# A change to a kernel

A Trainium2 kernel in raw Bass. Each change is traced through the code before it is run; then its result is given, and at the end why.

## The inputs

The reference program's inputs, by name, type and shape:

~~~text
x: float32 [8, 1024, 256]
adj: int32 [8, 1024, 1024]
L0_gnn_W: float32 [256, 256]
L0_gnn_a: float32 [512, 1]
L1_gnn_attn_w: float32 [3, 512]
L1_gnn_attn_b: float32 [3]
L1_gnn_W1: float32 [3, 256, 1024]
L1_gnn_b1: float32 [3, 1024]
L1_gnn_W2: float32 [3, 1024, 256]
L1_gnn_b2: float32 [3, 256]
L1_gnn_g1: float32 [3, 256]
L1_gnn_beta1: float32 [3, 256]
L1_gnn_g2: float32 [3, 256]
L1_gnn_beta2: float32 [3, 256]
L2_gnn_W_fc: float32 [32, 256]
L2_gnn_W_attn: float32 [1, 64]
L3_gnn_W: float32 [256, 256]
L3_gnn_a: float32 [512, 1]
~~~

## The kernel

This version passes the check below. Parts that the changes do not touch are left out, as marked.

~~~python
from contextlib import ExitStack
import concourse.bass as bass
from concourse import mybir
ALU = mybir.AluOpType
ACT = mybir.ActivationFunctionType
F32 = mybir.dt.float32
F16 = mybir.dt.float16
BF16 = mybir.dt.bfloat16
FP8 = mybir.dt.float8e4
I32 = mybir.dt.int32
U8 = mybir.dt.uint8
P = 128
BIG = float(2.0 ** 100)
ONE8 = 56.0
TINY = float(2.0 ** -60)
WSCALE = 64.0
EPS = 1e-5
SLOPE = 0.2
TILES = 16
RING = 4
LAYERS = 3
ROUNDS = [[("att", 0)]] + [[("att", l + 1), ("ffn", l)] for l in range(LAYERS)] + [[("att", 4)], [("att", 5)]]
SLOTS = [(g, passes) for passes in ROUNDS for g in range(2)]
PASSES = [(g, kind, i) for g, passes in SLOTS for kind, i in passes]
ALL_TILES = TILES * len(PASSES)
NEXT = 2
SIGNALS = {
    "mask_made": ("D", {"mask": 1}), "maskT_ps": ("P", {"maskT": 2}), "maskT_made": ("A", {"maskT": 2}),
    "diag_made": ("D", {"diag": 1}),
    "tr_ps": ("P", {"tr": 2}), "tr_hi": ("A", {"tr": 2}), "tr_lo": ("D", {"tr": 2}),
    "wh_ps": ("P", {"proj": 1}), "wh_hi": ("A", {"proj": 1}), "wh_lo": ("D", {"proj": 1}),
    "mean_ps": ("P", {"mean": 1}), "mean_hi": ("A", {"mean": 1}), "mean_lo": ("D", {"mean": 1}),
    "r_hi": ("A", {"right": 1}), "r_lo": ("G", {"right": 1}),
    "sp_made": ("D", {"split": 1}), "rows_ps": ("P", {"rows": 1}), "rows_made": ("A", {"rows": 1}),
    "t_ps": ("P", {"t": 1}), "t_made": ("A", {"t": 1}), "s8_ps": ("P", {"s8": 1}), "s8_made": ("A", {"s8": 1}),
    "spr_made": ("D", {"row_term": 1}), "rr_ps": ("P", {"rr": 2}), "rr_made": ("A", {"rr": 2}),
    "acc_free": ("D", {"take": 4}), "elu_min": ("D", {"clip": 1}), "r3_made": ("D", {"scale": 1}),
    "elu_exp": ("A", {"elu": 1}), "hb_made": ("G", {"b2": 1}),
    "l3_copy": ("A", {"l3": 4}), "var_made": ("D", {"stats": 1}), "rstd_made": ("G", {"norm": 1}), "ln_made": ("D", {"norm": 1}),
}
def norm_steps(name, g, half, d, extra):
    return [(("stats", g, name, half), {"D": d}), (("norm", g, name, half), {"G": d, "D": d + extra})]
# ... lines 43 to 46 left out
        for half in range(2):
# ... lines 48 to 56 left out
def score_steps(g, a, where):
    t = []
    for half in range(2):
        w = where[half]
        t.append((("split", g, a, half), {"D": w["split"]}))
        t.append((("rows", g, a, half), {"P": w["rows"][0], "A": w["rows"][1]}))
        if a < 5:
            t.append((("t", g, a, half), {"P": w["t"][0], "A": w["t"][1]}))
        t.append((("s8", g, a, half), {"P": w["t"][0], "A": w["t"][1]}))
        for d, cs in w["max"]:
            t.append((("max", g, a, half, cs), {"D": d}))
    t.append((("row_term", g, a), {"D": where["term"]}))
    if a in (0, 4):
        t.append((("mean", g, a), {"P": where["mean"], "A": where["mean"] + 3, "D": where["mean"] + 3}))
    t.append((("rr", g, a), {"P": where["rr"][0], "A": where["rr"][1]}))
    return t
def background(k):
    fast = len(SLOTS[k][1]) == 1
    if k == 0:
        g, p, a = 1, None, 0
    elif k < len(SLOTS) - 1:
        g, p, a = SLOTS[k - 1][0], SLOTS[k - 1][1][-1], (k - 1) // 2 + 1
    else:
        g, p, a = 0, ("att", 5), 0
    t = finish_steps(g, p, fast) if p else []
    if k == len(SLOTS) - 1:
        g = NEXT
    if a == 0:
        if g == 1:
            t += [(("mask", g, c), {"D": c}) for c in range(8)]
        t += [(("maskT", g, c), {"P": c + 1, "A": c + 4}) for c in range(8)]
        s = 0
        t += [(("tr", g, 0, half), {"P": 2 * half + 1 + s, "A": 2 * half + 4 + s, "D": 2 * half + 4 + s}) for half in range(2)]
        at_ = [4 + s, 4 + s, 5 + s, 5 + s, 7, 7, 8, 8]
        t += [(("proj", g, 0, c), {"P": at_[c], "A": at_[c] + 3, "D": at_[c] + 3}) for c in range(8)]
        t += score_steps(g, 0, FAST_PROJECTED)
    elif a == 5:
        t += [(("tr", g, 5, 0), {"P": 1, "A": 4, "D": 4}), (("tr", g, 5, 1), {"P": 5, "A": 8, "D": 8})]
        at_ = [3, 3, 4, 4, 7, 7, 8, 8]
        t += [(("proj", g, 5, c), {"P": at_[c], "A": at_[c] + 3, "D": at_[c] + 3}) for c in range(8)]
        t += score_steps(g, 5, FAST_PROJECTED)
    else:
        late = 7 if (p == ("ffn", LAYERS - 1)) else 6
        if fast:
            t += [(("cols", g, a, 0), {"D": 0}), (("right", g, a, 0), {"A": 1, "G": 4}),
                  (("cols", g, a, 1), {"D": late}), (("right", g, a, 1), {"A": late + 2, "G": late + 3})]
        else:
            t += [(("cols", g, a, 0), {"D": 14}), (("right", g, a, 0), {"A": 17, "G": 20}),
                  (("cols", g, a, 1), {"D": 16}), (("right", g, a, 1), {"A": 18, "G": 21})]
        if a == 1:
            t.append((("diag", g), {"D": 1 if fast else 17}))
        t += score_steps(g, a, FAST if fast else SLOW)
    if k == 7:
        t += [(("mask", NEXT, c), {"D": (23, 24, 25, 27, 28, 29, 30, 31)[c]}) for c in range(8)]
    return t
FAST = {0: {"split": 1, "rows": (1, 4), "t": (3, 6), "max": [(7, (0, 1, 2, 3)), (8, (4, 5, 6, 7))]},
        1: {"split": 7, "rows": (7, 10), "t": (9, 12), "max": [(12, (0, 1, 2)), (13, (3, 4, 5)), (14, (6, 7))]},
        "term": 14, "mean": 10, "rr": (13, 15)}
FAST_PROJECTED = {0: {"split": 8, "rows": (7, 10), "t": (8, 11), "max": [(11, (0, 1, 2, 3)), (12, (4, 5, 6, 7))]},
                  1: {"split": 11, "rows": (10, 12), "t": (11, 13), "max": [(13, (0, 1, 2, 3)), (14, (4, 5, 6, 7))]},
                  "term": 14, "mean": 12, "rr": (13, 15)}
SLOW = {0: {"split": 15, "rows": (14, 17), "t": (16, 19), "max": [(22, (0, 1, 2, 3, 4, 5, 6, 7))]},
        1: {"split": 16, "rows": (15, 18), "t": (17, 20), "max": [(23, (0, 1, 2, 3)), (24, (4, 5, 6, 7))]},
        "term": 25, "mean": 21, "rr": (24, 26)}
def foreground(k):
    g, passes = SLOTS[k]
    if passes == [("att", 5)]:
        return [(("scale", g, j), {"D": min(2 * j + 2, TILES - 1)}) for j in range(8)]
    i = passes[0][1]
    if len(passes) == 1:
        return [(("take", g, "att", i, 0), {"D": 10}), (("clip", g, i, 0), {"D": 10}), (("elu", g, i, 0), {"A": 11, "D": 12})] + norm_steps(f"att{i}", g, 0, 12, 2)
    l = passes[1][1]
    t = []
    for half, d in ((0, 10), (1, 18)):
        t.append((("take", g, "att", i, half), {"D": d}))
        t += norm_steps(f"att{i}", g, half, d, 2)
    t += [(("tr", g, ("ffn", l), 0), {"P": 12, "A": 15, "D": 15}), (("tr", g, ("ffn", l), 1), {"P": 18, "A": 21, "D": 21})]
    t += [(("b2", g, l, 0), {"G": 18}), (("b2", g, l, 1), {"G": 22}), (("take", g, "ffn", l, 0), {"D": 26})]
    t += norm_steps(f"ffn{l}", g, 0, 26, 1)
    if l == LAYERS - 1:
        t += [(("outer", g, 0), {"D": 27})] + norm_steps("outer", g, 0, 27, 2)
    return t
def timetable(engine, in_loop):
    if not in_loop:
        steps = [x for c in range(8) for x in (("mask", NEXT, c), ("maskT", NEXT, c))]
        for half in range(2):
            steps += [("tr", NEXT, 0, half)] + [("proj", NEXT, 0, c) for c in range(4 * half, 4 * half + 4)]
        steps += [x for half in range(2) for x in (("split", NEXT, 0, half), ("rows", NEXT, 0, half), ("t", NEXT, 0, half),
                                                   ("s8", NEXT, 0, half), ("max", NEXT, 0, half, tuple(range(8))))]
        steps += [("row_term", NEXT, 0), ("mean", NEXT, 0), ("rr", NEXT, 0)]
        parts = {"mask": "D", "maskT": "PA", "tr": "PAD", "proj": "PAD", "split": "D", "rows": "PA", "t": "PA", "s8": "PA",
                 "max": "D", "row_term": "D", "mean": "PAD", "rr": "PA"}
        return [(0, s) for s in steps if engine in parts[s[0]]]
    table, start = [], 0
    for k, (g, passes) in enumerate(SLOTS):
        table += [(start + at_[engine], s) for s, at_ in foreground(k) + background(k) if engine in at_]
        start += TILES * len(passes)
    table += [(start + at_[engine], s) for s, at_ in finish_steps(1, ("att", 5), False) if engine in at_]
    return sorted(table, key=lambda entry: entry[0])
def pass_index(g, kind, i):
    return PASSES.index((g, kind, i))
def begin_place(T):
    g, kind, i = PASSES[T // TILES]
    n = T % TILES
    if T < 3:
        return 0
    if kind == "ffn":
        return T - 3 if n > 3 else {0: T - 1, 1: T - 2, 2: T - 2, 3: T - 2}[n]
    first = T - n - (2 if len(SLOTS[slot_of(T - n - 1)][1]) == 1 else 3)
    return max(T - (4 if i == 5 else 3), first)
def slot_of(T):
    start = 0
    for k, (_, passes) in enumerate(SLOTS):
        start += TILES * len(passes)
        if T < start:
            return k
    raise ValueError(T)
def build(nc, x, adj, W0, a0, attn_w, attn_b, W1, b1, W2, b2, g1, beta1, g2, beta2, W_fc, W_attn, W3, a3, out):
    B, N, D = x.shape
    NC, DC, HALF = N // P, D // P, N // 2
    HC = NC // 2
    L, H = b1.shape
    KC = H // P
    OUT = W_fc.shape[0]
    R = D + 2
    assert (NC, HC * P, KC, L, B % 2) == (8, HALF, 8, LAYERS, 0)
    ctx = ExitStack()
    with ctx:
        def sb(name, shape, dt):
            return ctx.enter_context(nc.sbuf_tensor(name, shape, dt))
# ... lines 187 to 204 left out
        w_split = nc.dram_tensor("w_split", [L, 4, P, DC * H], F16, kind="Internal").ap()
        def pair(name, shape, dt):
            return [sb(f"{name}{g}", shape, dt) for g in range(2)]
        x_cur, x_in = pair("x_cur", [P, NC, D], F32), pair("x_in", [P, NC, D], F32)
        rh, rl = pair("rh", [P, NC, R], F16), pair("rl", [P, NC, R], F16)
        mask = pair("mask", [P, NC * N], FP8)
# ... lines 211 to 214 left out
        st = pair("st", [P, 2, NC], F32)
# ... lines 216 to 232 left out
        rows = sb("rows", [6, N], BF16)
# ... lines 234 to 242 left out
        acc = ctx.enter_context(nc.psum_tensor("acc", [P, 4, 512], F32))
        vu = ctx.enter_context(nc.psum_tensor("vu", [P, 2, 512], F32))
        misc = ctx.enter_context(nc.psum_tensor("misc", [P, 2, 512], F32))
        misc_flat = misc[:, :, :].rearrange("p a b -> p (a b)")
        def u8(m):
            return m[:, :].bitcast(U8)
        def diag_parts(m):
            n = (NC - 1) * (N + P)
            return [(m[:, 0:n].rearrange("p (c k) -> p c k", k=N + P)[:, :, 0:P], slice(0, NC - 1)),
                    (m[:, n:n + P].rearrange("p (c k) -> p c k", c=1), slice(NC - 1, NC))]
        def nodes(m, half):
            return m[:, half * HC:(half + 1) * HC, :]
        def flat(m):
            return m.rearrange("p c d -> p (c d)")
        s_load, s_dve, s_pool, s_pe, s_wload, s_wdone, s_wsave_0, s_wsave_1 = (
            ctx.enter_context(nc.semaphore(f"setup_{n}")) for n in ("load", "dve", "pool", "pe", "wload", "wdone", "wsave_0", "wsave_1"))
        s_wsave = (s_wsave_0, s_wsave_1)
        NW = 2 * L + 2
        stage = flat(x_in[0][:, :, :])
        def store(sp_, w):
            k = 0 if w < 2 + L else 2
            sp_.dma_start(w_split[(w - 2) % L, k:k + 2].rearrange("k p n -> p k n"),
                          wbuf[:, 2 * (w % 2):2 * (w % 2) + 2, :]).then_inc(s_wsave[w % 2], 16)
        with nc.Block() as block:
# ... lines 267 to 300 left out
            def _(pool):
                pool.memset(ident_f[:, :], 0.0).then_inc(s_pool, 1)
                pool.wait_ge(s_pool, 1)
                pool.affine_select(out=ident_f[:, :], in_=ident_f[:, :], compare_op=ALU.not_equal, fill=1.0,
                                   base=0, pattern=[[-1, P]], channel_multiplier=1).then_inc(s_pool, 1)
            @block.vector
            def _(dve):
                n = [0]
                def link(ins):
                    n[0] += 1
                    ins.then_inc(s_dve, 1)
                    dve.wait_ge(s_dve, n[0])
# ... lines 313 to 338 left out
                for w in range(NW):
                    dve.wait_ge(s_wload, 16 * (w + 1))
                    if w < 2:
# ... lines 342 to 354 left out
                        dve.scalar_tensor_tensor(out=wgl[:, w, :, 0:D], in0=src, scalar=WSCALE,
                                                 in1=wgh[:, w, :, 0:D], op0=ALU.mult, op1=ALU.subtract).then_inc(s_wdone, 1)
                    else:
                        if w >= 4:
# ... lines 359 to 361 left out
                        dve.scalar_tensor_tensor(out=lo, in0=stage, scalar=WSCALE, in1=hi,
                                                 op0=ALU.mult, op1=ALU.subtract).then_inc(s_wdone, 1)
                dve.wait_ge(s_pe, 1)
                dve.tensor_copy(score_v[:, L, :, :], acc[:, 0:2, 0:D])
            @block.tensor
            def _(pe):
                pe.wait_ge(s_dve, 3)
                for k in range(2):
                    last = pe.matmul(acc[:, k, 0:D], e1[0:OUT, 1 + k, 0:P], e2[0:OUT, 0, :], start=True, stop=True)
                last.then_inc(s_pe, 1)
# ... lines 372 to 375 left out
        sems = [ctx.enter_context(nc.semaphore(n)) for n in names]
# ... lines 377 to 381 left out
        def clear_semaphores():
            nc.sync.sem_clear(range(sems[0].num, sems[-1].num + 1))
            nc.all_engine_barrier()
        def emit(in_loop, pair_no, next_pair):
            tables = {e: timetable(e, in_loop) for e in "DAPG"}
            def at(sem, *step):
                engine, signals = SIGNALS[sem.name]
                value = 0
                for _, s in tables[engine]:
                    value += signals.get(s[0], 0)
                    if s == step:
                        return value
                raise KeyError(step)
            def chunk_free(q, c):
                g, kind, i = PASSES[q]
                if (kind, i) == ("att", 5):
                    return l3_copy, at(l3_copy, "l3", g) - 3 + c
                return acc_free, at(acc_free, "take", g, kind, i, 1) - 3 + c
            score_tiles = [T for T in range(ALL_TILES) if PASSES[T // TILES][1] == "att"]
            def run(engine, tile, step):
                table = list(tables[engine])
                for T in range(ALL_TILES if in_loop else 0):
                    tile(T, *PASSES[T // TILES], T % TILES)
                    while table and table[0][0] <= T:
                        step(*table.pop(0)[1])
                for _, s in table:
                    step(*s)
            def where(a, n):
                return (n // 2, n % 2) if a == 5 else (n % NC, n // NC)
            def prepared(g, a):
                return g == 0 and a == 0
            with nc.Block() as block:
                @block.sync
                def _(sp_):
                    def load_adj(g, b):
                        for c in range(NC):
                            e = at(mask_made, "mask", g, c)
                            if e > 2:
                                sp_.wait_ge(mask_made, e - 2)
                            sp_.dma_start(adj_sb[:, c % 2, :], adj[b, c * P:(c + 1) * P, :]).then_inc(adj_loaded[c % 2], 16)
                    def load_x(g, b):
                        sp_.dma_start(x_in[g % 2][:, :, :], x[b].rearrange("(c p) d -> p c d", p=P)).then_inc(x_loaded, 16)
                    def store_graph(g, b):
                        for half in range(2):
                            sp_.wait_ge(ln_made, at(ln_made, "norm", g, "att5", half))
                            sp_.dma_start(out[b, half * HALF:(half + 1) * HALF, :].rearrange("(c p) d -> p c d", p=P),
                                          nodes(x_cur[g], half)).then_inc(stored, 16)
                    if not in_loop:
                        load_x(NEXT, 0)
                        load_adj(NEXT, 0)
                        return
                    load_x(1, 2 * pair_no + 1)
                    load_adj(1, 2 * pair_no + 1)
                    for l in range(L):
                        if l >= 1:
                            sp_.wait_ge(tile_done, TILES * (pass_index(1, "ffn", l - 1) + 1))
                        for k in range(4):
                            sp_.dma_start(wbuf[:, k, :], w_split[l, k]).then_inc(w_loaded, 16)
                    load_adj(NEXT, 2 * next_pair)
                    sp_.wait_ge(r3_made, at(r3_made, "scale", 0, NC - 1))
                    sp_.wait_ge(x_loaded, 16)
                    load_x(NEXT, 2 * next_pair)
                    store_graph(0, 2 * pair_no)
                    store_graph(1, 2 * pair_no + 1)
                    sp_.wait_ge(stored, 64)
                @block.tensor
                def _(pe):
                    held = {0: None, 1: None}
                    def take_misc(bank, sem, value):
                        if held[bank]:
                            pe.wait_ge(*held[bank])
                        held[bank] = (sem, value)
                    def transpose_mask(g, c):
                        pe.wait_ge(mask_made, at(mask_made, "mask", g, c))
                        for b in range(2):
                            take_misc(b, maskT_made, at(maskT_made, "maskT", g, c) - 1 + b)
                            for j in range(HC):
                                col = c * N + (b * HC + j) * P
                                last = pe.matmul(misc[:, b, j * P:(j + 1) * P], mask[g % 2][:, col:col + P], ident_b[:, :],
                                                 start=True, stop=True)
                            last.then_inc(maskT_ps, 1)
                    def transpose_half(g, what, half):
                        if what == 0:
                            pe.wait_ge(x_loaded, 32 if in_loop and g == NEXT else 16)
                        elif what == 5:
                            pe.wait_ge(ln_made, at(ln_made, "norm", g, "att4", half))
                        else:
                            pe.wait_ge(ln_made, at(ln_made, "norm", g, f"att{what[1] + 1}", half))
                        src = (x_in if what == 0 else x_cur)[g % 2]
                        for fc in range(DC):
                            take_misc(fc, tr_lo, at(tr_lo, "tr", g, what, half) - 1 + fc)
                            for c in range(HC):
                                last = pe.transpose(misc[:, fc, c * P:(c + 1) * P],
                                                    src[:, half * HC + c, fc * P:(fc + 1) * P], ident_f[:, :])
                            last.then_inc(tr_ps, 1)
                    def project(g, a, c):
                        pe.wait_ge(tr_lo, at(tr_lo, "tr", g, a, c // HC))
                        take_misc(c % 2, wh_lo, at(wh_lo, "proj", g, a, c))
                        w = 0 if a == 0 else 1
                        for fc in range(DC):
                            for i, (y, wt) in enumerate([(yTh, wgh), (yTh, wgl), (yTl, wgh)]):
                                last = pe.matmul(misc[:, c % 2, 0:R], y[:, fc, c * P:(c + 1) * P], wt[:, w, fc, :],
                                                 start=(fc == 0 and i == 0), stop=(fc == DC - 1 and i == 2))
                        last.then_inc(wh_ps, 1)
                    def mean_of_r(g, a):
                        if a == 0:
                            pe.wait_ge(wh_lo, at(wh_lo, "proj", g, a, NC - 1))
                        else:
                            pe.wait_ge(r_hi, at(r_hi, "right", g, a, 1))
                            pe.wait_ge(r_lo, at(r_lo, "right", g, a, 1))
                        take_misc(0, mean_lo, at(mean_lo, "mean", g, a))
                        for c in range(NC):
                            for m in (rh, rl):
                                last = pe.matmul(misc[0:4, 0, 0:R], mean_w[:, :], m[g % 2][:, c, :],
                                                 start=(c == 0 and m is rh), stop=(c == NC - 1 and m is rl))
                        last.then_inc(mean_ps, 1)
                    def rows_of(g, a, half):
                        pe.wait_ge(sp_made, at(sp_made, "split", g, a, half))
                        take_misc(half, rows_made, at(rows_made, "rows", g, a, half))
                        for c in range(HC):
                            last = pe.matmul(misc[0:6, half, c * P:(c + 1) * P], sp[:, half * HC + c, :], ident_b[:, :],
                                             start=True, stop=True)
                        last.then_inc(rows_ps, 1)
                    def spread(name, g, a, half, pick, bank, done, made):
                        pe.wait_ge(rows_made, at(rows_made, "rows", g, a, half))
                        take_misc(bank, made, at(made, name, g, a, half))
                        pe.matmul(misc[:, bank, :], pick[:, :], rows[:, half * HALF:(half + 1) * HALF],
                                  start=True, stop=True).then_inc(done, 1)
                    def row_term(g, a):
                        pe.wait_ge(spr_made, at(spr_made, "row_term", g, a))
                        for b in range(2):
                            take_misc(b, rr_made, at(rr_made, "rr", g, a) - 1 + b)
                            for c in range(HC):
                                last = pe.matmul(misc[0:4, b, c * P:(c + 1) * P], spr[:, b * HC + c, :], ident_b[:, :],
                                                 start=True, stop=True)
                            last.then_inc(rr_ps, 1)
                    def step(name, g, *rest):
                        if name == "maskT":
                            transpose_mask(g, *rest)
                        if name == "tr":
                            transpose_half(g, *rest)
                        if name == "proj":
                            project(g, *rest)
                        if name == "mean":
                            mean_of_r(g, *rest)
                        if name == "rows":
                            rows_of(g, *rest)
                        if name == "t":
                            spread(name, g, *rest, pick_t, rest[1], t_ps, t_made)
                        if name == "s8":
                            spread(name, g, *rest, pick_s, 1 - rest[1], s8_ps, s8_made)
                        if name == "rr":
                            row_term(g, *rest)
                    def wait_bank(T):
                        if T >= 2:
                            if T - 2 in score_tiles:
                                pe.wait_ge(x_made, score_tiles.index(T - 2) + 1)
                            else:
                                pe.wait_ge(p_made, 2 * (T - 1))
                    def score_base(T, g, a, n):
                        j, half = where(a, n)
                        if not prepared(g, a):
                            if n == 0:
                                pe.wait_ge(rr_made, at(rr_made, "rr", g, a) - 1)
                                if a == 0:
                                    pe.wait_ge(maskT_made, at(maskT_made, "maskT", g, NC - 1))
                                if a == 1:
                                    pe.wait_ge(diag_made, at(diag_made, "diag", g))
                            if half == 1 and j == 0:
                                pe.wait_ge(rr_made, at(rr_made, "rr", g, a))
                        wait_bank(T)
                        pe.matmul(vu[:, T % 2, :], ident_big[:, :], maskT[g][:, j * N + half * HALF:j * N + (half + 1) * HALF],
# ... lines 554 to 559 left out
                    def wait_accumulator(T, half, c):
                        q = T // TILES
                        if half == 1:
                            pe.wait_ge(acc_free, at(acc_free, "take", *PASSES[q], 0) - 3 + c)
                        elif q > 0:
                            pe.wait_ge(*chunk_free(q - 1, c))
                    def aggregate(T, g, a, n):
                        j, half = where(a, n)
                        s = T % RING
                        if n == 0 and not prepared(g, a):
                            if a == 0:
                                pe.wait_ge(wh_lo, at(wh_lo, "proj", g, a, NC - 1))
                            else:
                                pe.wait_ge(r_hi, at(r_hi, "right", g, a, 1))
# ... lines 574 to 585 left out
                        if j == NC - 1 and a in (0, 4):
                            if half == 0 and not prepared(g, a):
                                pe.wait_ge(mean_lo, at(mean_lo, "mean", g, a))
                            for c in range(HC):
                                e_row = rowr[g][:, half * HALF + c * P:half * HALF + (c + 1) * P]
# ... lines 591 to 593 left out
                    def aggregate_columns(T, g, n):
                        j, half = where(5, n)
                        s = T % RING
                        if half == 0:
                            pe.wait_ge(r3_made, at(r3_made, "scale", g, j))
                        pe.wait_ge(pl_made, T + 1)
                        for c in range(HC):
# ... lines 601 to 603 left out
                            dst = acc[:, ic // 2, (ic % 2) * D:(ic % 2 + 1) * D]
                            for i, (p, r) in enumerate([(ph, rh), (ph, rl), (pl, rh)]):
                                last = pe.matmul(dst, p[:, s, c * P:(c + 1) * P], r[g][:, j, 0:D],
                                                 start=(j == 0 and i == 0 and ic % 2 == 0),
# ... lines 608 to 638 left out
                    def tile(T, g, kind, i, n):
                        while begun[0] < ALL_TILES and begin_place(begun[0]) <= T:
                            B_ = begun[0]
                            bg, bkind, bi = PASSES[B_ // TILES]
                            (score_base if bkind == "att" else hidden)(B_, bg, bi, B_ % TILES)
                            begun[0] += 1
                        if kind == "ffn":
                            contract(T, n)
                        elif i == 5:
                            aggregate_columns(T, g, n)
                        else:
                            aggregate(T, g, i, n)
                    run("P", tile, step)
                @block.scalar
                def _(act):
                    def step(name, g, *rest):
                        G = g % 2
                        if name == "maskT":
                            c, = rest
                            for b in range(2):
                                act.wait_ge(maskT_ps, at(maskT_ps, "maskT", g, c) - 1 + b)
                                act.activation(u8(maskT[G]).rearrange("p (j n) -> p j n", j=NC)[:, b * HC:(b + 1) * HC, c * P:(c + 1) * P],
                                               misc[:, b, :].rearrange("p (j n) -> p j n", j=HC),
                                               ACT.Copy, scale=ONE8).then_inc(maskT_made, 1)
                        if name == "tr":
                            what, half = rest
                            for fc in range(DC):
                                act.wait_ge(tr_ps, at(tr_ps, "tr", g, what, half) - 1 + fc)
                                act.activation(yTh[:, fc, half * HALF:(half + 1) * HALF], misc[:, fc, :], ACT.Copy).then_inc(tr_hi, 1)
                        if name == "proj":
                            a, c = rest
                            act.wait_ge(wh_ps, at(wh_ps, "proj", g, a, c))
                            dst = rh[G][:, c, 0:D] if a == 0 else x_in[G][:, c, :]
                            act.activation(dst, misc[:, c % 2, 0:D], ACT.Copy, scale=1.0 / WSCALE).then_inc(wh_hi, 1)
                        if name == "right":
                            a, half = rest
                            src, norm = {1: (x_in, "att0"), 2: (x_cur, "ffn0"), 3: (x_cur, "ffn1"), 4: (x_cur, "outer")}[a]
                            act.wait_ge(ln_made, at(ln_made, "norm", g, norm, half))
                            act.activation(rh[G][:, half * HC:(half + 1) * HC, 0:D], nodes(src[G], half), ACT.Copy).then_inc(r_hi, 1)
                        if name == "rows":
                            a, half = rest
                            act.wait_ge(rows_ps, at(rows_ps, "rows", g, a, half))
                            act.activation(rows[:, half * HALF:(half + 1) * HALF], misc[0:6, half, :], ACT.Copy).then_inc(rows_made, 1)
                        if name == "t":
                            a, half = rest
                            act.wait_ge(t_ps, at(t_ps, "t", g, a, half))
                            act.activation(t_row[:, half * HALF:(half + 1) * HALF], misc[:, half, :], ACT.Copy, scale=TINY).then_inc(t_made, 1)
                        if name == "s8":
                            a, half = rest
                            hs = slice(half * HALF, (half + 1) * HALF)
                            act.wait_ge(s8_ps, at(s8_ps, "s8", g, a, half))
                            if a == 5:
                                act.activation(t_row[:, hs], misc[:, 1 - half, :], ACT.Copy, scale=TINY)
                            act.activation(s8_row[G][:, hs], misc[:, 1 - half, :], ACT.Copy).then_inc(s8_made, 1)
                        if name == "mean":
                            act.wait_ge(mean_ps, at(mean_ps, "mean", g, *rest))
                            act.activation(mnh[G][:, :], misc[0:4, 0, 0:R], ACT.Copy).then_inc(mean_hi, 1)
                        if name == "rr":
                            for b in range(2):
                                act.wait_ge(rr_ps, at(rr_ps, "rr", g, *rest) - 1 + b)
                                act.activation(rowr[G][:, b * HALF:(b + 1) * HALF], misc[0:4, b, :], ACT.Copy).then_inc(rr_made, 1)
                        if name == "elu":
                            act.wait_ge(elu_min, at(elu_min, "clip", g, *rest))
                            act.activation(e2[:, :, :], e2[:, :, :], ACT.Exp).then_inc(elu_exp, 1)
                        if name == "l3":
                            act.wait_ge(tile_done, TILES * (pass_index(g, "att", 5) + 1))
                            for b in range(4):
                                e = (e1, e2)[b // 2]
                                act.activation(flat(e[:, 2 * (b % 2):2 * (b % 2) + 2, :]), acc[:, b, :], ACT.Copy).then_inc(l3_copy, 1)
                    def tile(T, g, kind, a, n):
                        s = T % RING
                        if T >= RING:
                            act.wait_ge(tile_done, T - RING + 1)
                        if kind == "att":
                            A = score_tiles.index(T)
                            act.wait_ge(x_made, A + 1)
                            if a < 5:
                                t_j = st[g][:, 1, n % NC:n % NC + 1]
                                act.activation(p32[:, s, :], xt[:, A % RING, :], ACT.Exp, bias=t_j).then_inc(p_made, 1)
                                act.activation(ph[:, s, :], xt[:, A % RING, :], ACT.Exp, bias=t_j).then_inc(p_made, 1)
                            else:
                                j, half = n // 2, n % 2
                                bias, scale = cbias[g][:, j:j + 1], keep[g][:, j:j + 1]
                                act.activation(p32[:, s, :], xt[:, A % RING, :], ACT.Exp, bias=bias, scale=scale,
                                               accum_out=csum[g][:, j, half:half + 1]).then_inc(p_made, 1)
                                act.activation(ph[:, s, :], xt[:, A % RING, :], ACT.Exp, bias=bias, scale=scale).then_inc(p_made, 1)
                        else:
                            act.wait_ge(v_ps, T + 1)
                            bias = b1c[:, a, n % KC:n % KC + 1]
                            act.activation(p32[:, s, :], vu[:, T % 2, :], ACT.Gelu, bias=bias, scale=1.0 / WSCALE).then_inc(p_made, 1)
                            act.activation(ph[:, s, :], vu[:, T % 2, :], ACT.Gelu, bias=bias, scale=1.0 / WSCALE).then_inc(p_made, 1)
                    run("A", tile, step)
                @block.gpsimd
                def _(pool):
                    def step(name, g, *rest):
# ... lines 734 to 738 left out
                        if name == "right":
                            a = rest[0]
                            pool.wait_ge(r_hi, at(r_hi, "right", g, a, half))
                            pool.tensor_tensor(rl[g][:, cs, 0:D], nodes((x_in if a == 1 else x_cur)[g], half),
                                               rh[g][:, cs, 0:D], ALU.subtract).then_inc(r_lo, 1)
                        if name == "b2":
                            l = rest[0]
# ... lines 746 to 748 left out
                    def tile(T, g, kind, a, n):
                        s = T % RING
                        pool.wait_ge(p_made, 2 * (T + 1))
                        pool.tensor_tensor(pl[:, s, :], p32[:, s, :], ph[:, s, :], ALU.subtract).then_inc(pl_made, 1)
                    run("G", tile, step)
                @block.vector
                def _(dve):
                    steps = [0]
                    def link(ins):
                        steps[0] += 1
                        ins.then_inc(dve_step, 1)
                        dve.wait_ge(dve_step, steps[0])
                    def lag(ins):
                        steps[0] += 1
                        ins.then_inc(dve_step, 1)
                        if steps[0] > 1:
                            dve.wait_ge(dve_step, steps[0] - 1)
                    def catch_up():
                        dve.wait_ge(dve_step, steps[0])
                    def make_mask(g, c):
                        e = at(mask_made, "mask", g, c)
                        dve.wait_ge(adj_loaded[c % 2], 16 * ((e - 1) // 2 + 1))
                        dve.tensor_scalar(u8(mask[g % 2])[:, c * N:(c + 1) * N], adj_sb[:, c % 2, :], 0, ONE8,
                                          ALU.is_le, ALU.mult).then_inc(mask_made, 1)
                    def take_diagonal(g):
                        if g == 1:
                            dve.wait_ge(maskT_made, at(maskT_made, "maskT", g, NC - 1))
                        for part, cs in diag_parts(u8(maskT[g])):
                            last = dve.tensor_tensor(maskD[g][:, cs, :].bitcast(U8), part,
                                                     ident_u8[:, :].unsqueeze(1).broadcast_to([P, cs.stop - cs.start, P]), ALU.mult)
                        last.then_inc(diag_made, 1)
                    def copy_transposed_low(g, what, half):
                        cs = slice(half * HALF, (half + 1) * HALF)
                        for fc in range(DC):
                            dve.wait_ge(tr_hi, at(tr_hi, "tr", g, what, half) - 1 + fc)
                            dve.tensor_tensor(yTl[:, fc, cs], misc[:, fc, :], yTh[:, fc, cs], ALU.subtract).then_inc(tr_lo, 1)
                    def take_projection(g, a, c):
                        G = g % 2
                        dve.wait_ge(wh_hi, at(wh_hi, "proj", g, a, c))
                        last = dve.tensor_scalar(st[G][:, :, c], misc[:, c % 2, D:R], 1.0 / WSCALE, None, ALU.mult)
                        if a == 0:
                            last = dve.scalar_tensor_tensor(out=rl[G][:, c, 0:D], in0=misc[:, c % 2, 0:D], scalar=1.0 / WSCALE,
                                                            in1=rh[G][:, c, 0:D], op0=ALU.mult, op1=ALU.subtract)
                        last.then_inc(wh_lo, 1)
                    def score_columns(g, a, half):
                        src = x_in if a == 1 else x_cur
                        for c in range(half * HC, (half + 1) * HC):
                            for k in range(2):
                                lag(dve.tensor_tensor_reduce(junk[:, k, 0:D], src[g][:, c, :], score_v[:, a - 1, k, :], 1.0, 0.0,
                                                             ALU.mult, ALU.add, st[g][:, k, c:c + 1]))
                        catch_up()
                    def split_scores(g, a, half):
                        G = g % 2
                        cs = slice(half * HC, (half + 1) * HC)
                        if a in (0, 5):
                            dve.wait_ge(wh_lo, at(wh_lo, "proj", g, a, (half + 1) * HC - 1))
                        if a in (1, 2, 3):
                            link(dve.tensor_scalar(st[G][:, 0, cs], st[G][:, 0, cs], ab[:, a - 1:a], None, ALU.add))
                        dve.tensor_scalar(c2[:, 0, cs], st[G][:, 0, cs], 1 - SLOPE, None, ALU.mult)
                        dve.tensor_scalar(n8t[G][:, cs], st[G][:, 1, cs], SLOPE - 1, None, ALU.mult)
                        link(dve.tensor_copy(c2[:, 1, cs], st[G][:, 1, cs]))
                        parts = sp[:, cs, :].rearrange("p c (v k) -> p v c k", v=2)
                        link(dve.tensor_copy(parts[:, :, :, 0], c2[:, :, cs]))
                        link(dve.tensor_tensor(res[:, :, cs], c2[:, :, cs], parts[:, :, :, 0], ALU.subtract))
                        link(dve.tensor_copy(parts[:, :, :, 1], res[:, :, cs]))
                        dve.tensor_tensor(parts[:, :, :, 2], res[:, :, cs], parts[:, :, :, 1], ALU.subtract).then_inc(sp_made, 1)
                    def maximum(g, a, half, chunks):
                        if chunks[0] == 0:
                            if a == 5:
                                dve.wait_ge(s8_made, at(s8_made, "s8", g, a, half))
                            else:
                                dve.wait_ge(t_made, at(t_made, "t", g, a, half))
                        m = u8((mask if a < 5 else maskT)[g % 2])
                        for c in chunks:
                            col = c * N + half * HALF
                            lag(dve.tensor_tensor_reduce(junk[:, c % 2, :], t_row[:, half * HALF:(half + 1) * HALF], m[:, col:col + HALF],
                                                         1.0, -3e38, ALU.subtract, ALU.max, hmax[:, half, c:c + 1]))
                    def split_row_term():
                        link(dve.tensor_copy(spr[:, :, 1], cterm[:, :]))
                        link(dve.tensor_tensor(resr[:, :], cterm[:, :], spr[:, :, 1], ALU.subtract))
                        link(dve.tensor_copy(spr[:, :, 2], resr[:, :]))
                        dve.tensor_tensor(spr[:, :, 3], resr[:, :], spr[:, :, 2], ALU.subtract).then_inc(spr_made, 1)
                    def leaky_maximum(G, a, other, scale):
                        catch_up()
                        link(dve.tensor_tensor(cmax[:, :], hmax[:, 0, :], hmax[:, 1, :], ALU.max))
                        if a in (1, 2, 3):
                            link(dve.scalar_tensor_tensor(out=cmax[:, :], in0=st[G][:, 1, :], scalar=TINY, in1=cmax[:, :],
                                                          op0=ALU.mult, op1=ALU.max))
                        link(dve.tensor_scalar(keep[G][:, :], cmax[:, :], -0.5, None, ALU.is_gt))
                        link(dve.scalar_tensor_tensor(out=cmax[:, :], in0=cmax[:, :], scalar=scale, in1=keep[G][:, :],
                                                      op0=ALU.mult, op1=ALU.mult))
                        link(dve.tensor_tensor(cmax[:, :], other, cmax[:, :], ALU.add))
                        link(dve.scalar_tensor_tensor(out=clk[:, :], in0=cmax[:, :], scalar=SLOPE, in1=cmax[:, :],
                                                      op0=ALU.mult, op1=ALU.max))
                    def make_row_term(g, a):
                        G = g % 2
                        s = st[G][:, 0, :]
                        if a == 5:
                            dve.memset(spr[:, :, 0], 0.0)
                            link(dve.tensor_scalar(cterm[:, :], s, SLOPE, None, ALU.mult))
                            split_row_term()
                            leaky_maximum(G, a, st[G][:, 1, :], 1 / TINY / (1 - SLOPE))
                            link(dve.tensor_tensor(clk[:, :], st[G][:, 1, :], clk[:, :], ALU.subtract))
                            link(dve.tensor_tensor(cbias[G][:, :], clk[:, :], keep[G][:, :], ALU.mult))
                            return
                        leaky_maximum(G, a, s, 1 / TINY)
                        dve.tensor_scalar(spr[:, :, 0], keep[G][:, :], 0.0, None, ALU.is_equal)
                        link(dve.scalar_tensor_tensor(out=cterm[:, :], in0=s, scalar=SLOPE, in1=clk[:, :],
                                                      op0=ALU.mult, op1=ALU.subtract))
                        split_row_term()
                    def norm_stats(g, name, half):
                        srcs = e1 if name in ("att0", "att4") else nodes(x_cur[g], half)
                        for c in range(HC):
                            last = dve.bn_stats(bst[:, c, :], srcs[:, c, :])
                        link(last)
                        for c in range(HC):
                            last = dve.bn_aggr(mv[:, half * HC + c, :], bst[:, c, :])
                        link(last)
                        cs = slice(half * HC, (half + 1) * HC)
                        dve.tensor_scalar(vare[:, cs], mv[:, cs, 1], EPS, None, ALU.add).then_inc(var_made, 1)
                    def norm_apply(g, name, half):
                        dve.wait_ge(rstd_made, at(rstd_made, "norm", g, name, half))
# ... lines 871 to 910 left out
                    def add_elu(g, a, half):
                        link(dve.scalar_tensor_tensor(out=flat(e1[:, :, :]), in0=flat(e1[:, :, :]), scalar=0.0,
                                                      in1=flat(nodes((x_in if a == 0 else x_cur)[g], half)), op0=ALU.max, op1=ALU.add))
                        dve.wait_ge(elu_exp, at(elu_exp, "elu", g, a, half))
                        link(dve.scalar_tensor_tensor(out=flat(e1[:, :, :]), in0=flat(e2[:, :, :]), scalar=-1.0,
                                                      in1=flat(e1[:, :, :]), op0=ALU.add, op1=ALU.add))
                    def scale_columns(g, j):
                        q = pass_index(g, "att", 5)
                        dve.wait_ge(p_made, 2 * (TILES * q + 2 * j + 2))
                        link(dve.tensor_tensor(rinv[:, j:j + 1], csum[g][:, j, 0:1], csum[g][:, j, 1:2], ALU.add))
                        link(dve.reciprocal(rinv[:, j:j + 1], rinv[:, j:j + 1]))
                        link(dve.tensor_scalar(rh[g][:, j, 0:D], x_in[g][:, j, :], rinv[:, j:j + 1], None, ALU.mult))
                        dve.scalar_tensor_tensor(out=rl[g][:, j, 0:D], in0=x_in[g][:, j, :], scalar=rinv[:, j:j + 1],
                                                 in1=rh[g][:, j, 0:D], op0=ALU.mult, op1=ALU.subtract).then_inc(r3_made, 1)
                    def step(name, g, *rest):
                        if name == "mask":
# ... lines 927 to 933 left out
                        if name == "mean":
                            dve.wait_ge(mean_hi, at(mean_hi, "mean", g, *rest))
                            dve.tensor_tensor(mnl[g % 2][:, :], misc[0:4, 0, 0:R], mnh[g % 2][:, :], ALU.subtract).then_inc(mean_lo, 1)
                        if name == "cols":
                            score_columns(g, *rest)
# ... lines 939 to 946 left out
                        if name == "clip":
                            dve.tensor_scalar(flat(e2[:, :, :]), flat(e1[:, :, :]), 0.0, None, ALU.min).then_inc(elu_min, 1)
                        if name == "elu":
                            add_elu(g, *rest)
# ... lines 951 to 967 left out
                    def tile(T, g, kind, a, n):
                        if kind == "ffn":
                            return
                        A = score_tiles.index(T)
# ... lines 972 to 977 left out
                        dve.scalar_tensor_tensor(out=xt[:, A % RING, :], in0=s8_row[g][:, half * HALF:(half + 1) * HALF],
                                                 scalar=n8t[g][:, j:j + 1], in1=vu[:, T % 2, :],
                                                 op0=ALU.max, op1=ALU.add).then_inc(x_made, 1)
                    run("D", tile, step)
            clear_semaphores()
# ... lines 983 to 985 left out
_INS = ["x", "adj", "L0_gnn_W", "L0_gnn_a", "L1_gnn_attn_w", "L1_gnn_attn_b", "L1_gnn_W1", "L1_gnn_b1", "L1_gnn_W2",
        "L1_gnn_b2", "L1_gnn_g1", "L1_gnn_beta1", "L1_gnn_g2", "L1_gnn_beta2", "L2_gnn_W_fc", "L2_gnn_W_attn",
        "L3_gnn_W", "L3_gnn_a"]
def kernel(**inputs):
# ... lines 990 to 995 left out
    for name in _INS:
        a = _np.ascontiguousarray(inputs[name])
        arrays[f"in_{name}_dram"] = a
        args.append(nc.dram_tensor(f"in_{name}_dram", a.shape, _mybir.dt.from_np(a.dtype), kind="ExternalInput").ap())
    shape = inputs["x"].shape
    o = nc.dram_tensor("out_0_dram", shape, _mybir.dt.float32, kind="ExternalOutput").ap()
# ... lines 1002 to 1005 left out
~~~

## The check

Each version is built for the chip and then run in the instruction-level simulator with its race detector on. The run must end, and the outputs must be finite and agree with the reference within bounds. A version can fail by a data race, a semaphore race, a deadlock, NaN or inf, wrong values, a read of memory that it has not written, or a refusal by the build. The simulator fills memory that was never written with NaN and refuses most reads of bytes that still belong to an earlier tile. The race detector takes semaphore waits and drains, with what follows from them, as order. Queue order serves between TensorE's matmuls and transposes, except in the row-tile case below; on another engine it does not order a compute instruction's write after an earlier compute instruction's read, whatever the distance. It also counts as data races, when nothing orders them, two engines on one PSUM bank and 32-partition quadrant, reads included; two matmuls from different row tiles of one tiling mode into one bank and quadrant; and two Pool instructions in which different Q7 cores both read or both write the same 16 partitions, the cores being counted from each operand's start partition. A wait on an engine's compute instruction covers its earlier compute instructions. Most reads of SBUF or PSUM bytes last written under another tensor's name are refused, padding included.

## Change 1, to the kernel above

~~~diff
--- before.py
+++ after.py
@@ -115,9 +115,9 @@
 FAST_PROJECTED = {0: {"split": 8, "rows": (7, 10), "t": (8, 11), "max": [(11, (0, 1, 2, 3)), (12, (4, 5, 6, 7))]},
                   1: {"split": 11, "rows": (10, 12), "t": (11, 13), "max": [(13, (0, 1, 2, 3)), (14, (4, 5, 6, 7))]},
                   "term": 14, "mean": 12, "rr": (13, 15)}
-SLOW = {0: {"split": 15, "rows": (14, 17), "t": (16, 19), "max": [(22, (0, 1, 2, 3, 4, 5, 6, 7))]},
-        1: {"split": 16, "rows": (15, 18), "t": (17, 20), "max": [(23, (0, 1, 2, 3)), (24, (4, 5, 6, 7))]},
-        "term": 25, "mean": 21, "rr": (24, 26)}
+SLOW = {0: {"split": 15, "rows": (17, 19), "t": (20, 22), "max": [(23, (0, 1, 2, 3, 4, 5, 6, 7))]},
+        1: {"split": 16, "rows": (17, 19), "t": (21, 23), "max": [(24, (0, 1, 2, 3)), (25, (4, 5, 6, 7))]},
+        "term": 25, "mean": 22, "rr": (25, 27)}
 def foreground(k):
     g, passes = SLOTS[k]
     if passes == [("att", 5)]:
~~~

### Trace

1. The diff has one hunk, the `SLOW` table. Half 0: `rows` (14, 17)→(17, 19), `t`/`s8` (16, 19)→(20, 22), `max` 22→23. Half 1: `rows` (15, 18)→(17, 19), `t`/`s8` (17, 20)→(21, 23), `max` 23/24→24/25. `mean` 21→22, `rr` (24, 26)→(25, 27). `split` and `term` stay. Touched by order, among others: both `misc` banks, `rows`, `t_row`, `s8_row`, `hmax` and the mask reads. `SLOW` serves slots 2 to 7.

2. Tensor order in a slow slot is now: tr half 0 (12), rows 0, rows 1 (17), tr half 1 (18), t 0, s8 0 (20), t 1, s8 1 (21), mean (22, slot 7 only), rr (25). Scalar order: tr 0 (15), rows 0 and 1 (19), tr 1 (21), t 0, s8 0 (22), t 1, s8 1 (23), mean (25), rr (27). The relative order matches, so each counter rises in the producer's order. Both lists come from the same tables, so `at` follows the move.

3. Can `misc` be overwritten while still read? `take_misc` keeps the last holder per bank. tr half 1 waits for `rows_made` of each half; t 0 (bank 0) and s8 0 (bank 1) wait for the two `tr_lo` values; t 1 waits for `s8_made` of half 0; s8 1 waits for `t_made` of half 0. Mean waits for s8 1. `pe.wait_ge(*held[bank])` closes this.

4. Does t 0 at place 20 hang, waiting for a `tr_lo` placed at 21? Vector's step at 21 needs `tr_hi`, issued after Scalar tile 21. That tile needs `v_ps` for offset 21, begun by `begin_place` at offset 18, and `tile_done` for offset 17. Both precede Tensor's step 20. Vector returns at once on ffn tiles. The earlier norm at 20 needs Pool's step at 18, which needs Scalar tile 18, begun at 16. No cycle.

5. t 1 at 21 waits for s8 0 on Scalar at 22; tile 22 was begun at 19. Mean at 22 waits for s8 1 on Scalar at 23; tile 23 (n = 7) was begun at 20. The rr step at 25 waits for Vector's `row_term` and mean at 25; Scalar tile 25 was begun at 22. The next slot's first score tile begins at offset 29, after rr at 25. The printed parts give no deadlock. `finish_steps` and `hidden` are partly or wholly left out, with no unseen line relied upon.

6. `t_row` reaches Vector at 22 and 23, and max reads at 23 and 24, behind `dve.wait_ge(t_made, ...)`. `row_term` at 25 follows max chunks 4 to 7 in list order, and `leaky_maximum` begins with `catch_up()`. That closes `hmax`.

7. Does the later max meet the masks of the next graph? In slot 7, `SLOTS[6]` gives g = 0 and a = 7 // 2 + 1 = 4. `maximum` reads `(mask if a < 5 else maskT)[g % 2]`, so `mask[0]`. The same slot adds `("mask", NEXT, c)` at D 23, 24, 25, 27, and so on; NEXT = 2, hence it also writes `mask[0]`.

8. Old order at 23: half 1 chunks 0 to 3 read, then mask 0 written, because `score_steps` precedes the mask entries in a stable sort. The lag after chunk 3 had already waited for chunk 2, so chunk 0 was read.

9. New order: at 23, max half 0 over chunks 0 to 7, then mask 0 writes columns 0 to N-1. At 24, max half 1 reads chunk 0 at column 0 + HALF, inside the overwritten range. Mask 1 at 24 follows chunk 1's read, and mask 2 at 25 follows chunk 2's. Chunk 0 of half 1 is the only misplaced read.

10. Is that read ordered after the write? `make_mask` ends in `.then_inc(mask_made, 1)` with no Vector wait. Before the chunk 0 read there is only the `t_made` wait for half 1, whose chain (`rows_made`, `t_ps`, Scalar at 23) does not contain mask 0. `lag` waits only after issuing its instruction, and `dve_step` does not count the mask. The Trainium skill, on VectorE's DRAIN, states that it does not make a same-engine read-after-write safe without a semaphore. This is an unordered write and read of the same bytes.

11. The data are also the wrong graph's. Yet `hmax` feeds the softmax shift and `keep`; a different shift largely cancels on normalising, and `keep` changes only if a row's neighbour test does. Wrong values are thus possible, not certain.

12. The forecast is a data race on `mask[0]`, chunk 0, second half, between mask 0 of NEXT and the group 0 attention 4 maximum in slot 7. It holds on every schedule. Wrong values rank second; deadlock is unlikely after steps 4 and 5.

Verdict before the run: it fails with a data race (chance of passing: 6 in 100).

### Result

The version failed with a data race.

~~~text
RaceCondition: Single-core race (core 0)
READ(mask0) without proper synchronization with prior op WRITE(mask0) which is DVE instruction #1593, but this READ is only synchronized with DVE instructions through #1590.
Prior Instruction I-12067 : DVE TensorScalarPtr wait:S[adj_loaded_0]>=80 out=[dt.uint8@mask0_set:[[8192, 128], [1, 1024]]] in=[dt.int32@adj_sb_set:[[2048, 128], [1, 1024]], 0, 56] op0=AluOpType.is_le reverse0=False op1=AluOpType.mult reverse1=False apply_transpose=False is_tensor_scalar_addr=False is_scalar_tensor_tensor=False is_tensor_tensor_scan=False negate_second_output=False  update:S[mask_made]++1
Current Instruction I-12069 : DVE TENSOR_TENSOR_REDUCE_SUB_MAX wait:S[t_made]>=16 out=[dt.bfloat16@junk_set:[[1024, 128], [1, 512]], dt.float32@hmax_set+8:[[16, 128], [1, 1]]] in=[dt.float32@t_row_set+512:[[1024, 128], [1, 512]], dt.uint8@mask0_set+512:[[8192, 128], [1, 512]], -300000000000000000000000000000000000000, 1] isa_opcode=174 verify=True op_name=TENSOR_TENSOR_REDUCE_SUB_MAX rd1_en=True subdim=0 shape=CustomDveShape.TTSS imm2=0.0 row=2 perf_max=0 stateful=False 
~~~

## Trying a fix

Steps 9 and 10 found it. WRITE #1593 (I-12067, `mask0_set`, columns from 0, 1024 wide) is mask 0 of `NEXT` at place 23; the `TENSOR_TENSOR_REDUCE_SUB_MAX` I-12069, reading `mask0_set+512`, is half 1, chunk 0 at 24, ordered only through #1590.

~~~diff
--- before.py
+++ after.py
@@ -108,5 +108,5 @@
         t += score_steps(g, a, FAST if fast else SLOW)
     if k == 7:
-        t += [(("mask", NEXT, c), {"D": (23, 24, 25, 27, 28, 29, 30, 31)[c]}) for c in range(8)]
+        t += [(("mask", NEXT, c), {"D": 24 + c}) for c in range(8)]
     return t
 FAST = {0: {"split": 1, "rows": (1, 4), "t": (3, 6), "max": [(7, (0, 1, 2, 3)), (8, (4, 5, 6, 7))]},
~~~

Mask 0 moves to 24, behind half 1 chunks 0 to 3 in the stable sort; the `lag` after chunk 3 has waited past chunk 0. Masks 1 and 2 move to 25 and 26, behind chunks 4 to 7 and the `catch_up()` of `row_term`; masks 3 to 7 keep their places. The maximum then reads its own graph. Counts follow through `at`. The remaining risk is a second fault in the moved score steps, later in the run. Chance of passing: 88 in 100.

The patched version passed the check.

The run confirms that moving the first masks suffices under the simulator's check; the patched version was not run on a chip. The patch cures the fault and keeps the whole `SLOW` edit. It gives up one place of earliness for masks 0 to 2. By the code only mask 0 had to move: masks 1 and 2 at 24 and 25 already followed awaited reads, but `(24, 24, 25, ...)` was not run. The lines of Vector's `step` that call `make_mask`, `maximum` and `make_row_term` are left out; the message shows the first two instructions at work, and the order behind `catch_up()` rests on the third call.

## Why change 1 failed

A refill of a reused buffer must come after the last read of the old contents of the bytes it writes, and be ordered after that read. In the passing kernel, place order and the stable sort put half 1's chunks 0 to 3 ahead of mask 0, and `lag` supplied the wait. A wait alone in the failing version would still have fed the next graph's mask to the maximum.

By the code a chip can read the next graph's mask, or a mix of its bytes and the old ones. How far the output moves is not run.

The trace in hindsight. The forecast was right. Steps 7 to 10 decided it. Step 7 has a slip: "a = 7 // 2 + 1 = 4" misquotes the code, which has `(k - 1) // 2 + 1`, that is 3 + 1 = 4; the value stands. Step 5's "no unseen line relied upon" goes too far: steps 4 and 5 count on `v_ps` and `tile_done`, whose increments are in left-out lines. Step 11's "largely cancels" leans on partly left-out lines of `aggregate`, and the failing run does not test it. The wrong graph's mask, which step 11 notes, is gone in the patched version by the same retiming. That version passed with the new `SLOW` places unchanged, which supports steps 3 to 5 on banks and deadlock.

To carry over. When a timetable entry that reads a reused buffer is moved later, list every entry of any engine, and every DMA, that refills the bytes it reads, modulo the buffer index, and check that each refill still comes after the last read of its bytes and is ordered after that read.
